# Phase-0 score cross term: transpose moved from TensorE to VectorE block transposes, with the sum on GpSimd

A Trainium2 kernel in raw Bass, reviewed for correctness before it was run.

## The reference

~~~python
import numpy as np
import jax
import jax.numpy as jnp
def _softmax(x, axis=-1):
    return jax.nn.softmax(x, axis=axis)
def _gelu(x):
    return jax.nn.gelu(x, approximate=True)
def _silu(x):
    return jax.nn.silu(x)
def _sigmoid(x):
    return jax.nn.sigmoid(x)
def _layernorm(x, axis=-1, eps=1e-05):
    m = jnp.mean(x, axis=axis, keepdims=True)
    v = jnp.var(x, axis=axis, keepdims=True)
    return (x - m) / jnp.sqrt(v + eps)
def _scatter_add(tgt, idx, src, axis=0):
    return tgt.at[idx].add(src)
def _segment_sum(src, seg, n):
    return jax.ops.segment_sum(src, seg, n)
kernel_name = 'mk_adj_preln_d2_adj_r2_f35004'
def setup_inputs(seed: int=0):
    np.random.seed(seed)
    _w = jnp.asarray
    def _rec_inputs():
        import jax
        import jax.numpy as jnp
        _gk = jax.random.key(seed)
        x = -0.0001538 + 1 * jax.random.normal(jax.random.fold_in(_gk, 1), (128, 64, 384), jnp.float32)
        _w = (1.0 + jnp.arange(64, dtype=jnp.float32)) ** (-0.5)
        _w = _w / _w.mean()
        _pij = jnp.clip(0.0625 * _w[:, None] * _w[None, :], 0.0, 1.0)
        _a = jax.random.uniform(jax.random.fold_in(_gk, 2), (128, 64, 64)) < _pij
        _af = _a.astype(jnp.float32)
        adj = _af
        return (x, adj)
    x, adj = _rec_inputs()
    def _L0_gnn_setup():
        import jax, jax.numpy as jnp
        import numpy as np
        LN_EPS = 1e-12
        def _digcn_forward(hidden_state, adjacency_matrix, Wl, bl, Ws, bs, Wr, br, ln_w, ln_b):
            B, S, D = hidden_state.shape
            temper = jnp.asarray(D, jnp.float32) ** 0.5
            i = jnp.arange(S)
            upper = (i[None, :] > i[:, None]).astype(hidden_state.dtype)
            lower = (i[None, :] < i[:, None]).astype(hidden_state.dtype)
            def layer(h, params):
                wl, b_l, ws, b_s, wr, b_r, g, beta = params
                u = jnp.einsum('bid,bjd->bij', h, h) / temper
                a = jax.nn.softmax(u, axis=-1)
                delta = a * adjacency_matrix
                attn = delta / (jnp.sum(delta, axis=-1, keepdims=True) + 1e-10)
                hl = h @ wl.T + b_l
                hs = h @ ws.T + b_s
                hr = h @ wr.T + b_r
                diag_a = jnp.diagonal(attn, axis1=1, axis2=2)
                ctx = jnp.einsum('bij,bjd->bid', attn * upper, hl) + diag_a[..., None] * hs + jnp.einsum('bij,bjd->bid', attn * lower, hr)
                mean = ctx.mean(-1, keepdims=True)
                var = ctx.var(-1, keepdims=True)
                o = (ctx - mean) / jnp.sqrt(var + LN_EPS) * g + beta
                return (jax.nn.relu(o), None)
            out, _ = jax.lax.scan(layer, hidden_state, (Wl, bl, Ws, bs, Wr, br, ln_w, ln_b))
            return out
        key = jax.random.key(seed)
        ks = jax.random.split(key, 6)
        B, S, D, L = (8, 512, 384, 2)
        scale = (1.0 / D) ** 0.5
        hidden_state = jax.random.normal(ks[0], (B, S, D), jnp.float32)
        adjacency_matrix = (jax.random.uniform(ks[1], (B, S, S)) < 0.05).astype(jnp.float32)
        Wl = jax.random.normal(ks[2], (L, D, D), jnp.float32) * scale
        Ws = jax.random.normal(ks[3], (L, D, D), jnp.float32) * scale
        Wr = jax.random.normal(ks[4], (L, D, D), jnp.float32) * scale
        bl = jnp.zeros((L, D), jnp.float32)
        bs = jnp.zeros((L, D), jnp.float32)
        br = jnp.zeros((L, D), jnp.float32)
        ln_w = jnp.ones((L, D), jnp.float32)
        ln_b = jnp.zeros((L, D), jnp.float32)
        return dict(hidden_state=hidden_state, adjacency_matrix=adjacency_matrix, Wl=Wl, bl=bl, Ws=Ws, bs=bs, Wr=Wr, br=br, ln_w=ln_w, ln_b=ln_b)
    _L0_gnn_all = _L0_gnn_setup()
    _L0_gnn_in = {k: v for k, v in _L0_gnn_all.items() if k in ('Wl', 'bl', 'Ws', 'bs', 'Wr', 'br', 'ln_w', 'ln_b')}
    del _L0_gnn_all
    def _L1_gnn_setup():
        import jax, jax.numpy as jnp
        import numpy as np
        B, L, H = (8, 1024, 384)
        LN_EPS = 1e-12
        key = jax.random.key(seed)
        ks = jax.random.split(key, 10)
        hidden_state = jax.random.normal(ks[0], (B, L, H), dtype=jnp.float32)
        adjacency = jax.random.randint(ks[1], (B, L, L), 0, 2).astype(jnp.float32)
        bound = 1.0 / np.sqrt(H)
        W_left = jax.random.normal(ks[2], (H, H), dtype=jnp.float32) * np.sqrt(2.0 / (H + H))
        b_left = jax.random.uniform(ks[3], (H,), minval=-bound, maxval=bound, dtype=jnp.float32)
        W_self = jax.random.normal(ks[4], (H, H), dtype=jnp.float32) * np.sqrt(2.0 / (H + H))
        b_self = jax.random.uniform(ks[5], (H,), minval=-bound, maxval=bound, dtype=jnp.float32)
        W_right = jax.random.normal(ks[6], (H, H), dtype=jnp.float32) * np.sqrt(2.0 / (H + H))
        b_right = jax.random.uniform(ks[7], (H,), minval=-bound, maxval=bound, dtype=jnp.float32)
        gamma = jnp.ones((H,), dtype=jnp.float32)
        beta = jnp.zeros((H,), dtype=jnp.float32)
        return {'hidden_state': hidden_state, 'adjacency': adjacency, 'W_left': W_left, 'b_left': b_left, 'W_self': W_self, 'b_self': b_self, 'W_right': W_right, 'b_right': b_right, 'gamma': gamma, 'beta': beta}
    _L1_gnn_all = _L1_gnn_setup()
    _L1_gnn_in = {k: v for k, v in _L1_gnn_all.items() if k in ('W_left', 'b_left', 'W_self', 'b_self', 'W_right', 'b_right', 'gamma', 'beta')}
    del _L1_gnn_all
    return {'x': x, 'adj': adj, 'L0_gnn_Wl': _L0_gnn_in['Wl'], 'L0_gnn_bl': _L0_gnn_in['bl'], 'L0_gnn_Ws': _L0_gnn_in['Ws'], 'L0_gnn_bs': _L0_gnn_in['bs'], 'L0_gnn_Wr': _L0_gnn_in['Wr'], 'L0_gnn_br': _L0_gnn_in['br'], 'L0_gnn_ln_w': _L0_gnn_in['ln_w'], 'L0_gnn_ln_b': _L0_gnn_in['ln_b'], 'L1_gnn_W_left': _L1_gnn_in['W_left'], 'L1_gnn_b_left': _L1_gnn_in['b_left'], 'L1_gnn_W_self': _L1_gnn_in['W_self'], 'L1_gnn_b_self': _L1_gnn_in['b_self'], 'L1_gnn_W_right': _L1_gnn_in['W_right'], 'L1_gnn_b_right': _L1_gnn_in['b_right'], 'L1_gnn_gamma': _L1_gnn_in['gamma'], 'L1_gnn_beta': _L1_gnn_in['beta']}
def reference(x, adj, L0_gnn_Wl, L0_gnn_bl, L0_gnn_Ws, L0_gnn_bs, L0_gnn_Wr, L0_gnn_br, L0_gnn_ln_w, L0_gnn_ln_b, L1_gnn_W_left, L1_gnn_b_left, L1_gnn_W_self, L1_gnn_b_self, L1_gnn_W_right, L1_gnn_b_right, L1_gnn_gamma, L1_gnn_beta):
    import jax
    import jax.numpy as jnp
    def _L0_gnn_ref(hidden_state, adjacency_matrix, Wl, bl, Ws, bs, Wr, br, ln_w, ln_b):
        import jax, jax.numpy as jnp
        import numpy as np
        LN_EPS = 1e-12
        def _digcn_forward(hidden_state, adjacency_matrix, Wl, bl, Ws, bs, Wr, br, ln_w, ln_b):
            B, S, D = hidden_state.shape
            temper = jnp.asarray(D, jnp.float32) ** 0.5
            i = jnp.arange(S)
            upper = (i[None, :] > i[:, None]).astype(hidden_state.dtype)
            lower = (i[None, :] < i[:, None]).astype(hidden_state.dtype)
            def layer(h, params):
                wl, b_l, ws, b_s, wr, b_r, g, beta = params
                u = jnp.einsum('bid,bjd->bij', h, h) / temper
                a = jax.nn.softmax(u, axis=-1)
                delta = a * adjacency_matrix
                attn = delta / (jnp.sum(delta, axis=-1, keepdims=True) + 1e-10)
                hl = h @ wl.T + b_l
                hs = h @ ws.T + b_s
                hr = h @ wr.T + b_r
                diag_a = jnp.diagonal(attn, axis1=1, axis2=2)
                ctx = jnp.einsum('bij,bjd->bid', attn * upper, hl) + diag_a[..., None] * hs + jnp.einsum('bij,bjd->bid', attn * lower, hr)
                mean = ctx.mean(-1, keepdims=True)
                var = ctx.var(-1, keepdims=True)
                o = (ctx - mean) / jnp.sqrt(var + LN_EPS) * g + beta
                return (jax.nn.relu(o), None)
            out, _ = jax.lax.scan(layer, hidden_state, (Wl, bl, Ws, bs, Wr, br, ln_w, ln_b))
            return out
        return _digcn_forward(hidden_state, adjacency_matrix, Wl, bl, Ws, bs, Wr, br, ln_w, ln_b)
    def _L1_gnn_ref(hidden_state, adjacency, W_left, b_left, W_self, b_self, W_right, b_right, gamma, beta):
        import jax, jax.numpy as jnp
        import numpy as np
        B, L, H = (8, 1024, 384)
        LN_EPS = 1e-12
        h = hidden_state
        d = h.shape[-1]
        n = h.shape[1]
        u = jnp.einsum('bld,bmd->blm', h, h) / jnp.sqrt(jnp.asarray(d, h.dtype))
        p = jax.nn.softmax(u, axis=-1)
        delta = p * adjacency
        attn = delta / (jnp.sum(delta, axis=2, keepdims=True) + 1e-10)
        h_left = jnp.einsum('bld,ed->ble', h, W_left) + b_left
        h_self = jnp.einsum('bld,ed->ble', h, W_self) + b_self
        h_right = jnp.einsum('bld,ed->ble', h, W_right) + b_right
        i = jnp.arange(n)[:, None]
        j = jnp.arange(n)[None, :]
        attn_left = jnp.where(j > i, attn, 0.0)
        attn_right = jnp.where(j < i, attn, 0.0)
        diag_a = jnp.diagonal(attn, axis1=1, axis2=2)
        ctx = jnp.einsum('blm,bmd->bld', attn_left, h_left) + diag_a[..., None] * h_self + jnp.einsum('blm,bmd->bld', attn_right, h_right)
        mu = jnp.mean(ctx, axis=-1, keepdims=True)
        var = jnp.mean(jnp.square(ctx - mu), axis=-1, keepdims=True)
        o = (ctx - mu) / jnp.sqrt(var + LN_EPS) * gamma + beta
        return jax.nn.relu(o)
    h = jnp.maximum(_layernorm(x, axis=-1), 0.0)
    x = x + _L0_gnn_ref(h, adj, L0_gnn_Wl, L0_gnn_bl, L0_gnn_Ws, L0_gnn_bs, L0_gnn_Wr, L0_gnn_br, L0_gnn_ln_w, L0_gnn_ln_b)
    h = jnp.maximum(_layernorm(x, axis=-1), 0.0)
    x = x + _L1_gnn_ref(h, adj, L1_gnn_W_left, L1_gnn_b_left, L1_gnn_W_self, L1_gnn_b_self, L1_gnn_W_right, L1_gnn_b_right, L1_gnn_gamma, L1_gnn_beta)
    return x
_drawn_inputs = setup_inputs
def setup_inputs(seed=0):
    import zlib
    import numpy as np
    out = dict(_drawn_inputs(seed))
    spreads = {'L0_gnn_bl': (0.0, 0.1),
     'L0_gnn_bs': (0.0, 0.1),
     'L0_gnn_br': (0.0, 0.1),
     'L0_gnn_ln_w': (1.0, 0.2),
     'L0_gnn_ln_b': (0.0, 0.1),
     'L1_gnn_gamma': (1.0, 0.2),
     'L1_gnn_beta': (0.0, 0.1)}
    factors = {'L1_gnn_b_left': 4.665, 'L1_gnn_b_self': 8.0, 'L1_gnn_b_right': 3.238}
    for name, (base, spread) in spreads.items():
        noise = np.random.default_rng([zlib.crc32(name.encode()), seed]).standard_normal(out[name].shape)
        drawn = base * np.exp(spread * noise) if base else spread * noise
        out[name] = jnp.asarray(drawn.astype(out[name].dtype))
    for name, factor in factors.items():
        out[name] = (out[name] * factor).astype(out[name].dtype)
    return out
~~~

## The kernel before

This version passed the check below.

Parts that the change does not touch are left out, as marked.

~~~python
import concourse.bass as bass
from concourse import mybir
from contextlib import ExitStack
F32 = mybir.dt.float32
F32R = mybir.dt.float32r
ALU = mybir.AluOpType
ACT = mybir.ActivationFunctionType
AX = mybir.AxisListType
P = 128
NODES = 64
D = 384
CH = D // P
DX = D + 2
TILES = 64
PAIRS = TILES // 2
PHASES = 3
STEPS = PHASES * PAIRS
SCALE = float(D) ** -0.5
LN_EPS = 1e-5
GNN_EPS = 1e-12
GUARD = 1e-10
WARM_UP = 3
HI, LO = 0, 1
LEFT, RIGHT, SELF = 0, 1, 2
ROW_GAMMA, ROW_BETA, ROW_LEFT, ROW_RIGHT, ROW_SELF = range(5)
PIECES = 3 * CH
Q = 32
QUARTERS = P // Q
RUN = 2 * CH * Q
PASSES = ((HI, HI), (HI, LO), (LO, HI))
HALVES = (slice(0, NODES), slice(NODES, P))
class Step:
    def __init__(self, phase, half, parity):
        self.half, self.parity = half, parity
        self.n = 2 * half + parity
        self.phase = self.n // PAIRS if isinstance(half, int) else phase
        self.g = self.n - PAIRS * self.phase
        self.bounded = self.phase != 1
        self.normal = self.n - (PAIRS if self.phase == 2 else 0)
    def before_bounded(self):
        return self.normal if self.bounded else PAIRS
    def ahead(self, k):
        parity = self.parity + k
        return Step(self.phase, self.half + parity // 2, parity % 2)
    def exists(self):
        return not isinstance(self.n, int) or 0 <= self.n < STEPS
    def tile(self, k):
        return 2 * self.n + k
    def slot(self, k):
        return bass.ds(2 * self.g + k, 1)
def at_least(eng, sem, value):
    if not isinstance(value, int) or value > 0:
        eng.wait_ge(sem, value)
PIECES_IN = {1: 2, PAIRS - 4: 1, PAIRS - 3: 2, PAIRS - 2: 2, PAIRS - 1: 2}
def pieces_of(s):
    if not isinstance(s.n, int) or s.phase + 1 == PHASES or s.g not in PIECES_IN:
        return []
    first = sum(count for g, count in PIECES_IN.items() if g < s.g)
    return [(s.phase + 1, first + i) for i in range(PIECES_IN[s.g])]
def walk(eng, body):
    for phase in range(PHASES):
        first, last = phase * PAIRS // 2, (phase + 1) * PAIRS // 2 - 1
        body(Step(phase, first, 0))
        body(Step(phase, first, 1))
        with eng.Fori(first + 1, last - 1) as half:
            body(Step(phase, half, 0))
            body(Step(phase, half, 1))
        for half in (last - 1, last):
            body(Step(phase, half, 0))
            body(Step(phase, half, 1))
def adj_gnn_program(nc, x, adj, weights, vectors, identity, triangles, out):
    x_pairs = x.rearrange("(g k p) d -> g p k d", k=2, p=P)
    out_pairs = out.rearrange("(g k p) d -> g p k d", k=2, p=P)
    squares = nc.dram_tensor("squares", (2, P, QUARTERS, RUN), F32, kind="Internal").ap()
    ctx = ExitStack()
    with ctx:
        def sb(name, shape, dt=F32):
            return ctx.enter_context(nc.sbuf_tensor(name, shape, dt))
        def bank(name):
            return ctx.enter_context(nc.psum_tensor(name, [P, 512], F32))
        def sem(name):
            return ctx.enter_context(nc.semaphore(name))
# ... lines 83 to 101 left out
        max_bias = sb("max_bias", [P, 2])
        max_diag = sb("max_diag", [P, 2, NODES], F32R)
        same_graph = sb("same_graph", [P, P], F32R)
        total = sb("total", [P, 2, 2])
# ... lines 106 to 119 left out
        ident = ident_r[:, :].bitcast(F32)
        first_raw = rows[:, TILES - PIECES:TILES]
        side_bank = [[bank("left_bank0"), bank("left_bank1")], [bank("right_bank0"), bank("right_bank1")]]
        context_bank = [bank("context_bank0"), bank("context_bank1")]
        score_bank = bank("score_bank")
        edge_bank = bank("edge_bank")
        first_bank = [edge_bank, score_bank]
        max_rows = edge_bank[:, 0:2 * NODES].rearrange("p (k i) -> p k i", k=2)
        score_copy = cross[:, :, 0:NODES]
        scores4 = score_bank[:, :].rearrange("p (k a j) -> p k a j", k=2, a=2)
        source = nodes[:, :].rearrange("p (k d) -> p k d", k=2)
        source_blocks = nodes[:, :].rearrange("p (n q y) -> p q n y", q=QUARTERS, y=Q)
        moved = nodes[:, :].rearrange("p (a e) -> p a e", a=QUARTERS)
        moved_rows = nodes[:, :].rearrange("p (a n r) -> p n a r", a=QUARTERS, r=Q)
        identity_in = sem("identity_in")
        triangles_in = sem("triangles_in")
        piece_in = [sem("piece_in0"), sem("piece_in1")]
        bias_rows_in = [sem("bias_rows_in0"), sem("bias_rows_in1")]
        norm_rows_in = [sem("norm_rows_in0"), sem("norm_rows_in1")]
# ... lines 139 to 157 left out
        squares_out = sem("squares_out")
        nodes_in = sem("nodes_in")
        first_moved = sem("first_moved")
        first_rounded = sem("first_rounded")
        node_hi = sem("node_hi")
        node_lo = sem("node_lo")
        scored = sem("scored")
        cross_copied = sem("cross_copied")
        cross_turned = sem("cross_turned")
        score_summed = sem("score_summed")
        max_done = sem("max_done")
        max_placed = sem("max_placed")
        max_bias_done = sem("max_bias_done")
        max_spread = sem("max_spread")
        total_done = sem("total_done")
        shift_done = sem("shift_done")
        exp_done = sem("exp_done")
        edge_done = sem("edge_done")
        own_done = sem("own_done")
# ... lines 177 to 206 left out
        def _(sp):
# ... lines 208 to 211 left out
            def load_residual(s):
                at_least(sp, post_done, s.tile(0) - 2)
# ... lines 214 to 222 left out
            def load_bias_rows(phase):
                if phase > 1:
                    for side in (LEFT, RIGHT):
                        sp.wait_ge(side_seeded[side], 2 * PAIRS * (phase - 1))
                    sp.wait_ge(self_seeded, 2 * PAIRS * (phase - 1))
                sp.dma_start(vector_rows[:, phase % 2, ROW_LEFT * D:(ROW_SELF + 1) * D].rearrange("p (v d) -> p v d", d=D),
                             vectors[phase, ROW_LEFT:ROW_SELF + 1].partition_broadcast(P)).then_inc(bias_rows_in[phase % 2], 16)
            def load_norm_rows(phase):
                if phase > 1:
                    sp.wait_ge(post_done, 2 * PAIRS * (phase - 1))
                sp.dma_start(vector_rows[:, phase % 2, ROW_GAMMA * D:(ROW_BETA + 1) * D].rearrange("p (v d) -> p v d", d=D),
                             vectors[phase, ROW_GAMMA:ROW_BETA + 1].partition_broadcast(P)).then_inc(norm_rows_in[phase % 2], 16)
            def store(s):
                at_least(sp, post_done, s.tile(2))
# ... lines 237 to 290 left out
            for k in range(2):
                sp.wait_ge(post_done, final.tile(k) + 1)
                sp.dma_start(out_pairs[final.g, :, k], rows[:, 2 * final.g + k]).then_inc(out_written[final.parity], 16)
            sp.wait_ge(out_written[0], 16 * PAIRS // 2)
            sp.wait_ge(out_written[1], 16 * (PAIRS // 2 + 1))
        @block.tensor
        def _(pe):
            def transpose_first(s):
                at_least(pe, score_summed, 2 * s.n)
                for k in range(2):
                    pe.wait_ge(source_ready, s.tile(k) + 1)
                    for c in range(CH):
                        mm = nc.tensor.transpose(first_bank[k][:, c * P:(c + 1) * P], source[:, k, c * P:(c + 1) * P], ident)
                    mm.then_inc(first_moved, 1)
            def scores(s):
                pe.wait_ge(node_hi, s.n + 1)
                pe.wait_ge(node_lo, s.n + 1)
                at_least(pe, score_summed, 2 * s.n)
                for k in range(2):
                    for c in range(CH):
                        t = node_t[:, s.parity, k, c].rearrange("p a r -> p (a r)")
                        mm = nc.tensor.matmul(score_bank[:, k * 256:(k + 1) * 256], t[:, 0:P], t,
                                              start=(k == 0 and c == 0), stop=(c == CH - 1), skip_group_check=True)
                mm.then_inc(scored, 1)
            def turn_cross(s):
                pe.wait_ge(cross_copied, s.n + 1)
                for k in range(2):
                    mm = nc.tensor.matmul(score_bank[:, k * 256:k * 256 + P], cross[:, k], ident_r[:, :],
                                          start=False, stop=True, skip_group_check=True)
                mm.then_inc(cross_turned, 1)
            def spread_max(s):
                pe.wait_ge(max_placed, s.n + 1 - PAIRS)
                nc.tensor.matmul(edge_bank[:, 0:2 * NODES], same_graph[:, :], max_diag[:, :, :].rearrange("p k i -> p (k i)"),
                                 start=True, stop=True).then_inc(max_spread, 1)
            def project(s, k, w, bank, done, within=None):
                for c in range(CH):
                    if c == CH - 1 and within is not None:
                        within()
                    for a, b in PASSES:
                        mm = nc.tensor.matmul(bank[:, 0:D], node_t[:, s.parity, k, c, a], weight[:, s.phase % 2, w, c, b],
                                              start=False, stop=(c, a) == (CH - 1, LO), skip_group_check=True)
                        if (c, a) == (CH - 1, LO):
                            mm.then_inc(done, 1)
            def weights_split(s, k, w):
                if isinstance(s.n, int) and s.g == 0 and k == 0:
                    if s.phase == 0:
                        pe.wait_ge(first_lo[w], CH)
                    else:
                        pe.wait_ge(piece_lo, (s.phase - 1) * PIECES + (w + 1) * CH)
            def project_side(s, k, side, within=None):
                pe.wait_ge(node_hi, s.n + 1)
                pe.wait_ge(node_lo, s.n + 1)
                pe.wait_ge(side_seeded[side], s.tile(k) + 1)
                weights_split(s, k, side)
                project(s, k, side, side_bank[side][k], side_product[side], within=within)
            def project_self(s, k):
                pe.wait_ge(self_seeded, s.tile(k) + 1)
                weights_split(s, k, SELF)
                project(s, k, SELF, context_bank[k], self_product)
            def weigh(s, k):
                pe.wait_ge(attn_hi, s.n + 1)
                pe.wait_ge(attn_lo, s.n + 1)
                pe.wait_ge(self_scaled, s.tile(k) + 1)
                for side in (RIGHT, LEFT):
                    pe.wait_ge(side_hi[side], s.tile(k) + 1)
                    pe.wait_ge(side_lo[side], s.tile(k) + 1)
                    for a, b in PASSES:
                        mm = nc.tensor.matmul(context_bank[k][:, 0:DX], attn_t[:, a, k, 1 - side], side_parts[:, side, b],
                                              start=False, stop=(side == LEFT and a == LO), skip_group_check=True)
                mm.then_inc(context_product, 1)
            def body(s):
                prev, nxt = s.ahead(-1), s.ahead(1)
                project_side(s, 0, RIGHT)
                if prev.exists():
                    weigh(prev, 1)
                project_side(s, 0, LEFT)
                if isinstance(s.n, int) and s.n == 0:
                    transpose_first(nxt)
                project_self(s, 0)
                if nxt.exists():
                    scores(nxt)
                project_side(s, 1, RIGHT)
                if nxt.exists():
                    turn_cross(nxt)
                weigh(s, 0)
                project_side(s, 1, LEFT, within=(lambda: spread_max(nxt)) if nxt.exists() and not nxt.bounded else None)
                project_self(s, 1)
            def open_bank(bank):
                return nc.tensor.matmul(bank[:, :], edge_block[:, 0, 0],
                                        edge_block[:, :, :, :].rearrange("p k u r -> p (k u r)"), start=True, stop=True)
            pe.wait_ge(consts_set, 1)
            for k in range(2):
                open_bank(side_bank[RIGHT][k])
                open_bank(side_bank[LEFT][k])
                mm = open_bank(context_bank[k])
            mm.then_inc(banks_open, 1)
            pe.wait_ge(ident_rounded, 1)
            start = Step(0, 0, 0)
            transpose_first(start)
            scores(start)
            open_bank(edge_bank)
            turn_cross(start)
            walk(pe, body)
            weigh(Step(2, STEPS // 2 - 1, 1), 1)
        @block.scalar
        def _(act):
            def fill_source(s, k):
                if isinstance(s.n, int) and s.n in (1, 2):
                    act.wait_ge(first_moved, 2 * s.n)
                elif isinstance(s.n, int) and s.n == 3:
                    act.wait_ge(nodes_turned, 1)
                elif not isinstance(s.n, int) or s.n > 3:
                    act.wait_ge(node_lo, s.n - 1)
                if s.phase == 1:
                    nc.scalar.activation(source[:, k:k + 1], rows[:, s.slot(k)], ACT.Relu).then_inc(source_ready, 1)
                else:
                    act.wait_ge(in_shift_done, s.normal + 1)
                    nc.scalar.activation(source[:, k:k + 1], rows[:, s.slot(k)], ACT.Relu, bias=in_shift[:, k:k + 1],
                                         scale=in_rstd[:, k:k + 1]).then_inc(source_ready, 1)
            def split_nodes(s):
                act.wait_ge(nodes_in, 16 * QUARTERS * (s.n - 1))
                nc.scalar.activation(node_rows(s, HI), moved_rows, ACT.Copy).then_inc(node_hi, 1)
            def split_first_nodes(s):
                for k in range(2):
                    act.wait_ge(first_moved, s.tile(k) + 1)
                    nc.scalar.activation(node_t[:, s.parity, k, :, HI], first_bank[k][:, 0:D].rearrange("p (c r) -> p c r", c=CH), ACT.Copy)\
                      .then_inc(first_rounded if k == 0 else node_hi, 1)
            def copy_cross(s):
                act.wait_ge(scored, s.n + 1)
                at_least(act, score_summed, 2 * s.n)
                nc.scalar.activation(cross[:, :, :], scores4[:, :, 1, :], ACT.Copy).then_inc(cross_copied, 1)
            def totals(s):
                act.wait_ge(max_bias_done, s.n + 1 - PAIRS)
                act.wait_ge(den_done, s.tile(0) - 2)
                for k in range(2):
                    nc.scalar.activation(score_copy[:, k], score[:, k], ACT.Exp, bias=max_bias[:, k:k + 1], scale=SCALE,
                                         accum_out=total[:, s.parity, k:k + 1]).then_inc(total_done, 1)
            def exponentials(s):
                if not s.bounded:
                    act.wait_ge(shift_done, s.n + 1 - PAIRS)
                    nc.scalar.activation(score[:, :, :], score[:, :, :], ACT.Exp, scale=SCALE).then_inc(exp_done, 2)
                    return
                act.wait_ge(score_summed, 2 * s.n + 2)
                at_least(act, den_done, s.tile(0) - 2)
                for k in range(2):
                    nc.scalar.activation(score[:, k], score[:, k], ACT.Exp, scale=SCALE,
                                         accum_out=total[:, s.parity, k:k + 1]).then_inc(exp_done, 1)
            def split_edges(s):
                act.wait_ge(blocks_placed, s.n + 1)
                at_least(act, context_product, s.tile(0))
                nc.scalar.activation(attn_t[:, HI].rearrange("p k u r -> p (k u r)"), edge_block[:, :, :, :].rearrange("p k u r -> p (k u r)"),
                                     ACT.Copy).then_inc(attn_hi, 1)
            def bias_row_here(s, k, w):
                if isinstance(s.n, int) and s.g == 0 and k == 0:
                    act.wait_ge(first_bias_in[w] if s.phase == 0 else bias_rows_in[s.phase % 2], 16)
            def seed_side(s, k, side):
                bias_row_here(s, k, side)
                at_least(act, side_lo[side], s.tile(k) - 1)
                nc.scalar.activation(side_bank[side][k][:, 0:D], vector_row(s.phase, ROW_LEFT + side), ACT.Copy)\
                  .then_inc(side_seeded[side], 1)
            def split_side(s, k, side):
                act.wait_ge(side_product[side], s.tile(k) + 1)
                at_least(act, context_product, s.tile(k))
                nc.scalar.activation(side_parts[:, side, HI, 0:D], side_bank[side][k][:, 0:D], ACT.Copy).then_inc(side_hi[side], 1)
            def seed_self(s, k):
                bias_row_here(s, k, SELF)
                at_least(act, centred, s.tile(k) - 1)
                nc.scalar.activation(context_bank[k][:, 0:DX], vector_row(s.phase, ROW_SELF, 2), ACT.Copy)\
                  .then_inc(self_seeded, 1)
            def scale_self(s, k):
                act.wait_ge(self_product, s.tile(k) + 1)
# ... lines 462 to 464 left out
            def split_piece(phase, i):
                n = (phase - 1) * PIECES + i
                act.wait_ge(piece_in[n % 2], 16 * (n // 2 + 1))
                nc.scalar.activation(piece_part(phase, i, HI), piece[:, n % 2], ACT.Copy).then_inc(piece_hi, 1)
            def split_first(w):
                act.wait_ge(first_in[w], 16)
                for i in range(w * CH, (w + 1) * CH):
                    nc.scalar.activation(piece_part(0, i, HI), first_raw[:, i], ACT.Copy).then_inc(first_hi[w], 1)
            def first_step(s):
                nxt, second, third = s.ahead(1), s.ahead(2), s.ahead(3)
# ... lines 475 to 534 left out
            act.wait_ge(identity_in, 16)
            nc.scalar.activation(ident_r[:, :], context[:, 0, 0:P], ACT.Copy).then_inc(ident_rounded, 1)
            start = Step(0, 0, 0)
            fill_source(start, 0)
# ... lines 539 to 552 left out
        def _(dve):
            def input_stats(s, k):
                if s.phase == 0:
                    dve.wait_ge(x_in[s.parity], 16 * (s.half + 1))
                at_least(dve, in_rstd_done, s.normal)
                nc.vector.bn_stats(in_stats[:, k], rows[:, s.slot(k)]).then_inc(in_stats_raw, 1)
# ... lines 559 to 562 left out
            def input_shift(s):
                dve.wait_ge(in_rstd_done, s.normal + 1)
                at_least(dve, source_ready, s.tile(0))
                nc.vector.scalar_tensor_tensor(in_shift[:, :], in_moments[:, :, 0], -1.0, in_rstd[:, :],
                                               ALU.mult, ALU.mult).then_inc(in_shift_done, 1)
            def turn_nodes(s):
                dve.wait_ge(source_ready, s.tile(2))
# ... lines 570 to 574 left out
            def split_first_nodes(s):
                for k in range(2):
                    if k == 0:
                        dve.wait_ge(first_rounded, s.n + 1)
                    else:
                        dve.wait_ge(node_hi, s.n + 1)
                    mm = nc.vector.tensor_tensor(node_t[:, s.parity, k, :, LO],
                                                 first_bank[k][:, 0:D].rearrange("p (c r) -> p c r", c=CH),
                                                 node_t[:, s.parity, k, :, HI].bitcast(F32), ALU.subtract)
                mm.then_inc(node_lo, 1)
            def sum_scores(s):
                dve.wait_ge(cross_turned, s.n + 1)
                for h, half in enumerate(HALVES):
                    nc.vector.tensor_tensor(score[half], scores4[half, :, 0, h * NODES:(h + 1) * NODES],
                                            cross[half, :, h * NODES:(h + 1) * NODES].bitcast(F32),
                                            ALU.add).then_inc(score_summed, 1)
            def row_maximum(s):
                dve.wait_ge(score_summed, 2 * s.n + 2)
                nc.vector.tensor_reduce(row_max[:, :], score[:, :, :], op=ALU.max, axis=AX.X).then_inc(max_done, 1)
            def place_max(s):
                dve.wait_ge(max_done, s.n + 1 - PAIRS)
                nc.vector.tensor_tensor(max_diag[:, :, :], tri[:, 4:5, :].to_broadcast([P, 2, NODES]),
                                        row_max[:, :].bitcast(F32).unsqueeze(2).to_broadcast([P, 2, NODES]), ALU.mult).then_inc(max_placed, 1)
                nc.vector.scalar_tensor_tensor(max_bias[:, :], row_max[:, :].bitcast(F32), 2 * SCALE, minus_half[:, :],
                                               ALU.mult, ALU.mult).then_inc(max_bias_done, 1)
            def shift_scores(s):
                dve.wait_ge(max_spread, s.n + 1 - PAIRS)
                dve.wait_ge(total_done, 2 * (s.n + 1 - PAIRS))
                nc.vector.tensor_tensor(score[:, :, :], score[:, :, :], max_rows, ALU.subtract).then_inc(shift_done, 1)
            def mask_edges(s):
# ... lines 605 to 609 left out
            def denominator(s, k):
                dve.wait_ge(context_product, s.tile(k) + 1)
                dve.wait_ge(exp_done, 2 * s.n + 2)
                at_least(dve, den_sq_done, s.n)
                nc.vector.scalar_tensor_tensor(den[:, k:k + 1], total[:, s.parity, k:k + 1], GUARD, context_bank[k][:, D:D + 1],
                                               ALU.mult, ALU.add).then_inc(den_done, 1)
            def diagonal(s):
                dve.wait_ge(own_done, s.n + 1)
                nc.vector.tensor_reduce(diag[:, s.parity], own_edge[:, :, :], op=ALU.add, axis=AX.X).then_inc(diag_done, 1)
            def squared_denominator(s):
                dve.wait_ge(den_done, s.tile(2))
# ... lines 621 to 633 left out
            def split_side(s, k, side):
                dve.wait_ge(side_hi[side], s.tile(k) + 1)
                nc.vector.tensor_tensor(side_parts[:, side, LO, 0:D], side_bank[side][k][:, 0:D],
                                        side_parts[:, side, HI, 0:D].bitcast(F32), ALU.subtract).then_inc(side_lo[side], 1)
            def context_stats(s, k):
                dve.wait_ge(context_product, s.tile(k) + 1)
                nc.vector.bn_stats(stats[:, k], context_bank[k][:, 0:D]).then_inc(stats_done, 1)
            def gather_moments(s, k):
                dve.wait_ge(stats_done, s.tile(k) + 1)
                nc.vector.memset(gate[:, 2 + k:3 + k], 0.0)
                nc.vector.bn_aggr(moments[:, k], stats[:, k]).then_inc(moments_done, 1)
            def spreads(s):
                dve.wait_ge(moments_done, s.tile(2))
                dve.wait_ge(den_sq_done, s.n + 1)
                nc.vector.scalar_tensor_tensor(spread[:, :], den_sq[:, :], GNN_EPS, moments[:, :, 1],
                                               ALU.mult, ALU.add).then_inc(spread_done, 1)
            def centre(s, k):
                if isinstance(s.n, int) and s.g == 0:
                    dve.wait_ge(norm_rows_in[s.phase % 2], 16 * (s.phase // 2 + 1))
                dve.wait_ge(moments_done, s.tile(k) + 1)
                at_least(dve, post_done, s.tile(k) - 1)
# ... lines 655 to 657 left out
            def norm(s, k):
                dve.wait_ge(rstd_done, s.n + 1)
                dve.wait_ge(centred, s.tile(k) + 1)
                to, done = (rows[:, s.slot(k)], post_done) if s.phase == 0 else (context[:, k:k + 1], normed)
                nc.vector.scalar_tensor_tensor(to, context[:, k:k + 1], rstd[:, k:k + 1],
                                               vector_row(s.phase, ROW_BETA).unsqueeze(1),
                                               ALU.mult, ALU.add).then_inc(done, 1)
            def residual(s, k):
                dve.wait_ge(normed, s.tile(k) + 1 - 2 * PAIRS)
                if s.phase == 1:
                    dve.wait_ge(residual_in[s.parity], 16 * (s.half + 1 - PAIRS // 2))
                nc.vector.scalar_tensor_tensor(rows[:, s.slot(k)], context[:, k:k + 1], 0.0, rows[:, s.slot(k)], ALU.max, ALU.add).then_inc(post_done, 1)
            def gather_stats(s):
                for k in range(2):
                    input_stats(s, k)
                    gather_input(s, k)
            def first_step(s):
                nxt, second, third, fourth = s.ahead(1), s.ahead(2), s.ahead(3), s.ahead(4)
                diagonal(s)
                split_first_nodes(nxt)
                split_side(s, 0, RIGHT)
                gather_stats(second)
                split_side(s, 0, LEFT)
                split_edges(s)
                input_shift(second)
                sum_scores(nxt)
                turn_nodes(second)
                split_side(s, 1, RIGHT)
                gather_stats(third)
                context_stats(s, 0)
                denominator(s, 0)
                mask_edges(nxt)
                input_shift(third)
                gather_moments(s, 0)
                turn_nodes(third)
                centre(s, 0)
                split_side(s, 1, LEFT)
                gather_stats(fourth)
                input_shift(fourth)
            def body(s):
                if isinstance(s.n, int) and s.n == 0:
                    return first_step(s)
                prev, nxt, third, fourth = s.ahead(-1), s.ahead(1), s.ahead(3), s.ahead(4)
                diagonal(s)
                if nxt.exists():
# ... lines 703 to 711 left out
                if third.exists():
                    turn_nodes(third)
                split_side(s, 0, LEFT)
                split_edges(s)
                if prev.exists():
                    centre(prev, 1)
                if fourth.exists() and fourth.bounded:
                    input_stats(fourth, 0)
                    input_stats(fourth, 1)
                if prev.exists():
                    norm(prev, 0)
                if nxt.exists():
                    sum_scores(nxt)
                if nxt.exists() and not nxt.bounded:
                    row_maximum(nxt)
                    place_max(nxt)
                if fourth.exists() and fourth.bounded:
                    gather_input(fourth, 0)
                    gather_input(fourth, 1)
                if prev.exists() and prev.phase > 0:
                    residual(prev, 0)
                split_side(s, 1, RIGHT)
                if prev.exists():
                    norm(prev, 1)
                context_stats(s, 0)
                denominator(s, 0)
                if nxt.exists() and nxt.bounded:
                    mask_edges(nxt)
                gather_moments(s, 0)
                if fourth.exists() and fourth.bounded:
                    input_shift(fourth)
                if nxt.exists() and not nxt.bounded:
                    shift_scores(nxt)
                if prev.exists() and prev.phase > 0:
                    residual(prev, 1)
                centre(s, 0)
                if nxt.exists() and not nxt.bounded:
                    mask_edges(nxt)
                split_side(s, 1, LEFT)
            start = Step(0, 0, 0)
            nc.vector.memset(edge_block[:, :, :, :], 0.0)
            for h, half in enumerate(HALVES):
                nc.vector.memset(same_graph[half, half].bitcast(F32), 1.0)
                nc.vector.memset(same_graph[half, HALVES[1 - h]].bitcast(F32), 0.0)
            nc.vector.memset(side_parts[:, :, HI, D:D + 1].bitcast(F32), 1.0)
            nc.vector.memset(side_parts[:, :, LO, D:D + 1].bitcast(F32), 0.0)
# ... lines 758 to 760 left out
            nc.vector.memset(minus_half[:, :], -0.5)
            nc.vector.memset(ln_eps[:, :], LN_EPS).then_inc(consts_set, 1)
            gather_stats(start)
            input_shift(start)
            gather_stats(start.ahead(1))
            split_first_nodes(start)
            input_shift(start.ahead(1))
            split_first(RIGHT)
            split_first(LEFT)
            sum_scores(start)
            mask_edges(start)
            split_first(SELF)
            walk(dve, body)
            final = Step(2, STEPS // 2 - 1, 1)
            context_stats(final, 1)
            denominator(final, 1)
            gather_moments(final, 1)
            squared_denominator(final)
            spreads(final)
            centre(final, 1)
            for k in range(2):
                norm(final, k)
                residual(final, k)
        @block.gpsimd
        def _(pool):
            def input_rstd(s):
                pool.wait_ge(in_stats_done, 2 * s.normal + 2)
                at_least(pool, source_ready, s.tile(0))
                nc.gpsimd.tensor_tensor(in_spread[:, :], in_moments[:, :, 1], ln_eps[:, :], ALU.add).then_inc(in_spread_done, 1)
                pool.wait_ge(in_spread_done, s.normal + 1)
                nc.gpsimd.tensor_tensor(in_rstd[:, :], in_spread[:, :], minus_half[:, :], ALU.pow).then_inc(in_rstd_done, 1)
            def output_rstd(s):
                pool.wait_ge(spread_done, s.n + 1)
                nc.gpsimd.tensor_tensor(rstd[:, :], spread[:, :], minus_half[:, :], ALU.pow).then_inc(rstd_done, 1)
            def place_edges(s):
                pool.wait_ge(edge_done, s.n + 1)
                at_least(pool, diag_done, s.n)
                nc.gpsimd.tensor_tensor(own_edge[:, :, :], edge[:, :, :], tri[:, 4:5, :].to_broadcast([P, 2, NODES]), ALU.mult)\
                  .then_inc(own_done, 1)
                at_least(pool, attn_lo, s.n)
                nc.gpsimd.tensor_tensor(edge_block[:, :, :, :].rearrange("p k u (h j) -> p k (u h) j", h=2),
                                        edge[:, :, :].unsqueeze(2).to_broadcast([P, 2, 4, NODES]),
                                        tri[:, 0:4, :].unsqueeze(1).to_broadcast([P, 2, 4, NODES]), ALU.mult).then_inc(blocks_placed, 1)
            def split_piece(phase, i):
                n = (phase - 1) * PIECES + i
                pool.wait_ge(piece_hi, n + 1)
                nc.gpsimd.tensor_tensor(piece_part(phase, i, LO), piece[:, n % 2], piece_part(phase, i, HI).bitcast(F32),
                                        ALU.subtract).then_inc(piece_lo, 1)
            def first_step(s):
                input_rstd(s.ahead(2))
                input_rstd(s.ahead(3))
                place_edges(s.ahead(1))
                input_rstd(s.ahead(4))
            def body(s):
                if isinstance(s.n, int) and s.n == 0:
                    return first_step(s)
                prev, nxt, fourth = s.ahead(-1), s.ahead(1), s.ahead(4)
                pieces = pieces_of(s)
                if prev.exists():
                    output_rstd(prev)
                if fourth.exists() and fourth.bounded:
                    input_rstd(fourth)
                if len(pieces) > 0:
                    split_piece(*pieces[0])
                if len(pieces) > 1:
                    split_piece(*pieces[1])
                if nxt.exists():
                    place_edges(nxt)
            pool.wait_ge(consts_set, 1)
            start = Step(0, 0, 0)
            input_rstd(start)
            input_rstd(start.ahead(1))
            pool.wait_ge(triangles_in, 16)
            place_edges(start)
            walk(pool, body)
            output_rstd(Step(2, STEPS // 2 - 1, 1))
def kernel(**inputs):
    import numpy as np
    import concourse.bacc as bacc
    from concourse.bass_utils import run_bass_kernel_spmd
    given = {name: np.asarray(value) for name, value in inputs.items()}
    def layer(kind, name):
        return [given["L0_gnn_" + kind[0]][0], given["L0_gnn_" + kind[0]][1], given["L1_gnn_" + kind[1]]][name]
    matrices = [[layer(kind, n) for kind in (("Wl", "W_left"), ("Wr", "W_right"), ("Ws", "W_self"))] for n in range(PHASES)]
    rows = [[layer(kind, n) for kind in (("ln_w", "gamma"), ("ln_b", "beta"), ("bl", "b_left"), ("br", "b_right"), ("bs", "b_self"))]
            for n in range(PHASES)]
    below = np.tril(np.ones((NODES, NODES), np.float32), -1)
    empty = np.zeros_like(below)
    own = np.eye(NODES, dtype=np.float32)
    triangles = [np.stack(t, axis=1) for t in ([below.T, empty, below, empty, own], [empty, below.T, empty, below, own])]
    arrays = {
        "x": np.ascontiguousarray(given["x"].reshape(TILES * P, D)),
        "adj": np.ascontiguousarray(given["adj"].transpose(0, 2, 1).reshape(TILES, P, NODES).transpose(1, 0, 2)),
        "weights": np.ascontiguousarray(np.stack([np.stack([m.T.reshape(CH, P, D) for m in ms]) for ms in matrices])
                                        .reshape(PHASES, 3 * CH, P, D)),
# ... lines 856 to 860 left out
    aps = [nc.dram_tensor(name, a.shape, mybir.dt.from_np(a.dtype), kind="ExternalInput").ap() for name, a in arrays.items()]
    out = nc.dram_tensor("out", (TILES * P, D), F32, kind="ExternalOutput").ap()
# ... lines 863 to 866 left out
~~~

## The change

In phase 0 the transposed cross term of the hi/lo score product no longer goes through a TensorE matmul with the identity. VectorE transposes the two 64-row diagonal blocks straight out of `score_bank` in 32×32 squares. It first transposes every square in place and then rewrites the off-diagonal squares in their swapped quadrants. GpSimd adds ScalarE's copy of the untransposed term, and `sum_scores` adds that sum to the hi·hi product. The scratch reuses `own_edge` and half of `cross`, while phases 1 and 2 keep the matmul route.

~~~diff
--- before.py
+++ after.py
@@ -35,8 +35,9 @@
         self.n = 2 * half + parity
         self.phase = self.n // PAIRS if isinstance(half, int) else phase
         self.g = self.n - PAIRS * self.phase
         self.bounded = self.phase != 1
+        self.squared = self.phase == 0
         self.normal = self.n - (PAIRS if self.phase == 2 else 0)
     def before_bounded(self):
         return self.normal if self.bounded else PAIRS
     def ahead(self, k):
@@ -125,8 +126,10 @@
         edge_bank = bank("edge_bank")
         first_bank = [edge_bank, score_bank]
         max_rows = edge_bank[:, 0:2 * NODES].rearrange("p (k i) -> p k i", k=2)
         score_copy = cross[:, :, 0:NODES]
+        cross_upper = cross[:, 0, :].rearrange("p (k j) -> p k j", k=2)
+        cross_lower = own_edge[:, :, :]
         scores4 = score_bank[:, :].rearrange("p (k a j) -> p k a j", k=2, a=2)
         source = nodes[:, :].rearrange("p (k d) -> p k d", k=2)
         source_blocks = nodes[:, :].rearrange("p (n q y) -> p q n y", q=QUARTERS, y=Q)
         moved = nodes[:, :].rearrange("p (a e) -> p a e", a=QUARTERS)
@@ -163,8 +166,11 @@
         node_lo = sem("node_lo")
         scored = sem("scored")
         cross_copied = sem("cross_copied")
         cross_turned = sem("cross_turned")
+        squares_turned = sem("squares_turned")
+        lower_turned = sem("lower_turned")
+        cross_added = sem("cross_added")
         score_summed = sem("score_summed")
         max_done = sem("max_done")
         max_placed = sem("max_placed")
         max_bias_done = sem("max_bias_done")
@@ -312,9 +318,9 @@
                         mm = nc.tensor.matmul(score_bank[:, k * 256:(k + 1) * 256], t[:, 0:P], t,
                                               start=(k == 0 and c == 0), stop=(c == CH - 1), skip_group_check=True)
                 mm.then_inc(scored, 1)
             def turn_cross(s):
-                pe.wait_ge(cross_copied, s.n + 1)
+                pe.wait_ge(cross_copied, 2 * s.n + 2)
                 for k in range(2):
                     mm = nc.tensor.matmul(score_bank[:, k * 256:k * 256 + P], cross[:, k], ident_r[:, :],
                                           start=False, stop=True, skip_group_check=True)
                 mm.then_inc(cross_turned, 1)
@@ -369,9 +375,9 @@
                 project_self(s, 0)
                 if nxt.exists():
                     scores(nxt)
                 project_side(s, 1, RIGHT)
-                if nxt.exists():
+                if nxt.exists() and not nxt.squared:
                     turn_cross(nxt)
                 weigh(s, 0)
                 project_side(s, 1, LEFT, within=(lambda: spread_max(nxt)) if nxt.exists() and not nxt.bounded else None)
                 project_self(s, 1)
@@ -388,9 +394,8 @@
             start = Step(0, 0, 0)
             transpose_first(start)
             scores(start)
             open_bank(edge_bank)
-            turn_cross(start)
             walk(pe, body)
             weigh(Step(2, STEPS // 2 - 1, 1), 1)
         @block.scalar
         def _(act):
@@ -417,9 +422,13 @@
                       .then_inc(first_rounded if k == 0 else node_hi, 1)
             def copy_cross(s):
                 act.wait_ge(scored, s.n + 1)
                 at_least(act, score_summed, 2 * s.n)
-                nc.scalar.activation(cross[:, :, :], scores4[:, :, 1, :], ACT.Copy).then_inc(cross_copied, 1)
+                if not s.squared:
+                    nc.scalar.activation(cross[:, :, :], scores4[:, :, 1, :], ACT.Copy).then_inc(cross_copied, 2)
+                    return
+                for h, half in enumerate(HALVES):
+                    nc.scalar.activation(cross_upper[half], scores4[half, :, 1, h * NODES:(h + 1) * NODES], ACT.Copy).then_inc(cross_copied, 1)
             def totals(s):
                 act.wait_ge(max_bias_done, s.n + 1 - PAIRS)
                 act.wait_ge(den_done, s.tile(0) - 2)
                 for k in range(2):
@@ -581,14 +590,28 @@
                     mm = nc.vector.tensor_tensor(node_t[:, s.parity, k, :, LO],
                                                  first_bank[k][:, 0:D].rearrange("p (c r) -> p c r", c=CH),
                                                  node_t[:, s.parity, k, :, HI].bitcast(F32), ALU.subtract)
                 mm.then_inc(node_lo, 1)
+            def turn_cross(s):
+                dve.wait_ge(cross_copied, 2 * s.n + 2)
+                for h, half in enumerate(HALVES):
+                    mm = nc.vector.transpose(cross_lower[half], scores4[half, :, 1, h * NODES:(h + 1) * NODES])
+                mm.then_inc(squares_turned, 1)
+                dve.wait_ge(squares_turned, s.n + 1)
+                for q in range(QUARTERS):
+                    to, side, at = q ^ 1, q % 2, q // 2 * NODES
+                    mm = nc.vector.transpose(cross_lower[to * Q:(to + 1) * Q, :, side * Q:(side + 1) * Q],
+                                             scores4[q * Q:(q + 1) * Q, :, 1, at + (1 - side) * Q:at + (2 - side) * Q])
+                mm.then_inc(lower_turned, 1)
             def sum_scores(s):
-                dve.wait_ge(cross_turned, s.n + 1)
+                if s.squared:
+                    dve.wait_ge(cross_added, s.n + 1)
+                else:
+                    dve.wait_ge(cross_turned, s.n + 1 - PAIRS)
                 for h, half in enumerate(HALVES):
+                    other = cross_lower[half] if s.squared else cross[half, :, h * NODES:(h + 1) * NODES].bitcast(F32)
                     nc.vector.tensor_tensor(score[half], scores4[half, :, 0, h * NODES:(h + 1) * NODES],
-                                            cross[half, :, h * NODES:(h + 1) * NODES].bitcast(F32),
-                                            ALU.add).then_inc(score_summed, 1)
+                                            other, ALU.add).then_inc(score_summed, 1)
             def row_maximum(s):
                 dve.wait_ge(score_summed, 2 * s.n + 2)
                 nc.vector.tensor_reduce(row_max[:, :], score[:, :, :], op=ALU.max, axis=AX.X).then_inc(max_done, 1)
             def place_max(s):
@@ -679,10 +702,11 @@
                 gather_stats(second)
                 split_side(s, 0, LEFT)
                 split_edges(s)
                 input_shift(second)
+                turn_cross(nxt)
+                turn_nodes(second)
                 sum_scores(nxt)
-                turn_nodes(second)
                 split_side(s, 1, RIGHT)
                 gather_stats(third)
                 context_stats(s, 0)
                 denominator(s, 0)
@@ -719,9 +743,11 @@
                     input_stats(fourth, 0)
                     input_stats(fourth, 1)
                 if prev.exists():
                     norm(prev, 0)
-                if nxt.exists():
+                if nxt.exists() and nxt.squared:
+                    turn_cross(nxt)
+                if nxt.exists() and not nxt.squared:
                     sum_scores(nxt)
                 if nxt.exists() and not nxt.bounded:
                     row_maximum(nxt)
                     place_max(nxt)
@@ -730,8 +756,10 @@
                     gather_input(fourth, 1)
                 if prev.exists() and prev.phase > 0:
                     residual(prev, 0)
                 split_side(s, 1, RIGHT)
+                if nxt.exists() and nxt.squared:
+                    sum_scores(nxt)
                 if prev.exists():
                     norm(prev, 1)
                 context_stats(s, 0)
                 denominator(s, 0)
@@ -766,8 +794,9 @@
             split_first_nodes(start)
             input_shift(start.ahead(1))
             split_first(RIGHT)
             split_first(LEFT)
+            turn_cross(start)
             sum_scores(start)
             mask_edges(start)
             split_first(SELF)
             walk(dve, body)
@@ -788,8 +817,11 @@
                 at_least(pool, source_ready, s.tile(0))
                 nc.gpsimd.tensor_tensor(in_spread[:, :], in_moments[:, :, 1], ln_eps[:, :], ALU.add).then_inc(in_spread_done, 1)
                 pool.wait_ge(in_spread_done, s.normal + 1)
                 nc.gpsimd.tensor_tensor(in_rstd[:, :], in_spread[:, :], minus_half[:, :], ALU.pow).then_inc(in_rstd_done, 1)
+            def add_cross(s):
+                pool.wait_ge(lower_turned, s.n + 1)
+                nc.gpsimd.tensor_tensor(cross_lower, cross_lower, cross_upper.bitcast(F32), ALU.add).then_inc(cross_added, 1)
             def output_rstd(s):
                 pool.wait_ge(spread_done, s.n + 1)
                 nc.gpsimd.tensor_tensor(rstd[:, :], spread[:, :], minus_half[:, :], ALU.pow).then_inc(rstd_done, 1)
             def place_edges(s):
@@ -808,8 +840,9 @@
                                         ALU.subtract).then_inc(piece_lo, 1)
             def first_step(s):
                 input_rstd(s.ahead(2))
                 input_rstd(s.ahead(3))
+                add_cross(s.ahead(1))
                 place_edges(s.ahead(1))
                 input_rstd(s.ahead(4))
             def body(s):
                 if isinstance(s.n, int) and s.n == 0:
@@ -819,8 +852,10 @@
                 if prev.exists():
                     output_rstd(prev)
                 if fourth.exists() and fourth.bounded:
                     input_rstd(fourth)
+                if nxt.exists() and nxt.squared:
+                    add_cross(nxt)
                 if len(pieces) > 0:
                     split_piece(*pieces[0])
                 if len(pieces) > 1:
                     split_piece(*pieces[1])
@@ -830,8 +865,9 @@
             start = Step(0, 0, 0)
             input_rstd(start)
             input_rstd(start.ahead(1))
             pool.wait_ge(triangles_in, 16)
+            add_cross(start)
             place_edges(start)
             walk(pool, body)
             output_rstd(Step(2, STEPS // 2 - 1, 1))
 def kernel(**inputs):
~~~

## The check

The check is the build for the chip, then a run in the instruction-level simulator with its race detector on. The run must end, and the outputs must be finite and agree with the reference within bounds. The ways it can end:

A. it passes
B. a data race: two accesses to the same memory (SBUF, PSUM or DRAM) that nothing orders, a PSUM bank conflict among them
C. a semaphore race: a wait that different increments can meet, or an increment or clear that is not ordered with a wait and can change what the wait sees
D. deadlock or hang: instructions wait on each other for ever, whether the build finds the cycle, the simulator stops, or the run times out
E. NaN or inf turns up in an output or on the way
F. wrong values: finite, but they differ from the reference by more than the check allows
G. a read of memory that was never written or still holds another tile's data, or an access out of bounds
H. the build refuses the kernel: no space, an operand or instruction that the hardware rules do not allow, or a check of the builder such as low-precision accumulation
I. the chip stops the program with an error

## The review, before the run

**Block arithmetic: safe.** The skill's VectorE page says the transpose works in 32×32 squares only. The first pass is therefore right on the diagonal squares, and the second must swap the other two.
- q=0 reads rows 0–31, columns 32–63, and writes partitions 32–63, columns 0–31.
- q=1 does the reverse. q=2 and q=3 repeat this with `at` = 64.
- The overwrite of the first pass is fenced by `dve.wait_ge(squares_turned, s.n + 1)`.

**PSUM `score_bank`: safe.** ScalarE's two copies finish before VectorE reads, by `cross_copied >= 2n+2`. The next PE write waits on `score_summed`.

**`own_edge` as scratch: safe.**
- `diagonal(s)` has waited for `own_done`, and `turn_cross(nxt)` comes after its `diag_done`: ScalarE waits for `diag_done` in `scale_self(s, 0)`, ahead of `copy_cross(nxt)`, whose `cross_copied` `turn_cross(nxt)` waits for.
- `place_edges(nxt)` waits for `edge_done`, which follows `sum_scores(nxt)`.

**`cross_upper`: safe.** The next `copy_cross` waits on `score_summed`, which follows `cross_added`.

**Counts: safe.**
- `cross_copied` gains two per step in every phase.
- `cross_turned` starts at n=32, and its wait is `s.n + 1 - PAIRS` = 1 there.
- `squares_turned`, `lower_turned` and `cross_added` each gain one for n = 0..31.

**General `body`: no cycle.** GpSimd runs `input_rstd(fourth)` before `add_cross(nxt)`. VectorE runs `gather_input(fourth, …)` before the moved `sum_scores(nxt)`, so the statistics arrive first.

**`first_step`: a cycle.** GpSimd issues:
1. `input_rstd(s.ahead(2))`
2. `input_rstd(s.ahead(3))`
3. `add_cross(s.ahead(1))`

The second call has n=3. Its line `pool.wait_ge(in_stats_done, 2 * s.normal + 2)` needs 8.

VectorE's `gather_stats` calls give two each. `start` and `start.ahead(1)` run before the walk, and `gather_stats(second)` runs in `first_step`, making 6. The two that reach 8 come from `gather_stats(third)`.

VectorE's new order is `turn_cross(nxt)`, `turn_nodes(second)`, `sum_scores(nxt)`, `split_side(s, 1, RIGHT)`, `gather_stats(third)`. For n=1, `sum_scores` now executes `dve.wait_ge(cross_added, s.n + 1)`, which needs 2. `add_cross(start)` gave 1. The second increment is `add_cross(s.ahead(1))`, queued behind the blocked `input_rstd`.

VectorE therefore waits for GpSimd's second `cross_added`, while GpSimd waits for VectorE's seventh and eighth `in_stats_done`. Both queues are in order and nobody else raises either semaphore.

The old version escaped because `sum_scores(nxt)` waited on PE. GpSimd's next item, `place_edges(s.ahead(1))`, needed `mask_edges(nxt)`, which follows `gather_stats(third)`. Putting `add_cross(s.ahead(1))` ahead of `input_rstd(s.ahead(3))` would remove the cycle.

**Second suspicion: prologue order of `edge_block`.** `open_bank(edge_bank)` reads `edge_block` after `scores(start)`. Formerly `turn_cross(start)` followed it on PE. Its `cross_turned` increment led through `sum_scores`, the exponentials and `edge_done` to GpSimd's write of `edge_block` in `place_edges(start)`.

With that matmul gone, the shown chain starts at `scored`, raised before `open_bank(edge_bank)`. Nothing shown orders the read before the write. Part of ScalarE's prologue is left out, so this is less certain than the cycle. If the race detector stops at the first unordered pair, it would report this earlier, because `place_edges(start)` runs before the cycle closes.

**Numerics and dtypes.** The transposed term is now unrounded fp32, which can only help. The transposes read fp32 PSUM and appear to write fp32 SBUF. Input and output quadrants differ in the second pass, a small build risk. GpSimd touches SBUF only.

**Least trust:** GpSimd's `first_step` order against VectorE's.

Chances: A 2%, B 30%, C 1%, D 62%, E 1%, F 1%, G 1%, H 2%, I 0%.

Forecast: D

## The result

The version failed with a data race.

~~~text
RaceCondition: Single-core race (core 0)
WRITE(edge_block) without proper synchronization with prior op READ(edge_block) which is PE instruction #19, but this WRITE is only synchronized with PE instructions through #18.
Prior Instruction I-571 :  PE Matmult out=[dt.float32@edge_bank_set:[[512, 128], [1, 512]]] in=[dt.float32@edge_block_set:[[512, 128], [1, 512]], dt.float32@edge_block_set:[[512, 128], [1, 128]]] start_tensor_calc=True stop_tensor_calc=True tile_size=(128, 128) tile_position=(0, 0) 
Current Instruction I-7154 :  PL TensorTensor out=[dt.float32@edge_block_set:[[512, 128], [1, 512]]] in=[dt.float32@edge_set:[[128, 128], [64, 2], [0, 4], [1, 64]], dt.float32@tri_set:[[320, 128], [0, 2], [1, 256]]] op=AluOpType.mult  update:S[blocks_placed]++1
~~~

## The repair

A later version passed the same check. Against the failing version:

~~~diff
--- before.py
+++ after.py
@@ -388,19 +388,18 @@
             for k in range(2):
                 open_bank(side_bank[RIGHT][k])
                 open_bank(side_bank[LEFT][k])
                 mm = open_bank(context_bank[k])
             mm.then_inc(banks_open, 1)
             pe.wait_ge(ident_rounded, 1)
             start = Step(0, 0, 0)
             transpose_first(start)
             scores(start)
-            open_bank(edge_bank)
             walk(pe, body)
             weigh(Step(2, STEPS // 2 - 1, 1), 1)
         @block.scalar
         def _(act):
             def fill_source(s, k):
                 if isinstance(s.n, int) and s.n in (1, 2):
                     act.wait_ge(first_moved, 2 * s.n)
                 elif isinstance(s.n, int) and s.n == 3:
                     act.wait_ge(nodes_turned, 1)
@@ -834,20 +833,20 @@
                                         edge[:, :, :].unsqueeze(2).to_broadcast([P, 2, 4, NODES]),
                                         tri[:, 0:4, :].unsqueeze(1).to_broadcast([P, 2, 4, NODES]), ALU.mult).then_inc(blocks_placed, 1)
             def split_piece(phase, i):
                 n = (phase - 1) * PIECES + i
                 pool.wait_ge(piece_hi, n + 1)
                 nc.gpsimd.tensor_tensor(piece_part(phase, i, LO), piece[:, n % 2], piece_part(phase, i, HI).bitcast(F32),
                                         ALU.subtract).then_inc(piece_lo, 1)
             def first_step(s):
                 input_rstd(s.ahead(2))
+                add_cross(s.ahead(1))
                 input_rstd(s.ahead(3))
-                add_cross(s.ahead(1))
                 place_edges(s.ahead(1))
                 input_rstd(s.ahead(4))
             def body(s):
                 if isinstance(s.n, int) and s.n == 0:
                     return first_step(s)
                 prev, nxt, fourth = s.ahead(-1), s.ahead(1), s.ahead(4)
                 pieces = pieces_of(s)
                 if prev.exists():
                     output_rstd(prev)
~~~

## Which parts matter

Each of these was run through the same check:

- only the part of the repair at lines 397 to 397 (from `open_bank(edge_bank)`) of the failing version: deadlocked ("DeadlockException: Deadlock detected! / simulate(): machine quiescent with 31 timeline(s) still parked — deadlock: /   core 0 I-3332: parked on DeviceAcquire { device: Engine { engine: Activation, component: WAIT_STAGE }, role: OTHER, parts: DeviceParts { mask: 65535, mode: 0 } }")
- only the part of the repair at lines 843 to 844 (from `input_rstd(s.ahead(3))`) of the failing version: failed with a data race, as before

## Why

**The fault.** The change deletes `turn_cross(start)` from the PE prologue but leaves `open_bank(edge_bank)` in place. That matmul reads `edge_block` as both operands and carries no `then_inc`.

In the old version the next PE instructions were the matmuls of `turn_cross(start)`, ending in `mm.then_inc(cross_turned, 1)`. `sum_scores(start)` waited on `cross_turned`. After it came `score_summed`, the exponentials, `edge_done`, and `pool.wait_ge(edge_done, s.n + 1)` in `place_edges(start)`. That chain ran through a PE instruction later than the read, so it ordered GpSimd's write of `edge_block` after it.

In the new version `sum_scores(start)` waits on `cross_added`. `add_cross(start)` waits on `lower_turned`, VectorE's `turn_cross(start)` waits on `cross_copied`, and `copy_cross` waits on `scored`. The last matmul of `scores(start)` raises `scored`, and `open_bank(edge_bank)` comes after it.

**The numbers in the message.** Counting PE matmuls and transposes from 1, the prologue has 6 in the `open_bank` loop, 6 in `transpose_first(start)` and 6 in `scores(start)`. Number 18 raises `scored`, and number 19 is `open_bank(edge_bank)`. The tool says the read is "PE instruction #19" and the write is "only synchronized with PE instructions through #18".

The write must be `place_edges(start)`, GpSimd's first write of `edge_block`. A later `place_edges` would follow scores that PE computes inside the walk, beyond number 19.

**The second fault, hidden behind the first.** In `first_step`, GpSimd's code order is `input_rstd(s.ahead(3))`, then `add_cross(s.ahead(1))`. VectorE's code order is `sum_scores(nxt)`, then `gather_stats(third)`. GpSimd's first item needs `in_stats_done` at 8, and only 6 are raised before `gather_stats(third)`. VectorE's first item needs `cross_added` at 2, and only `add_cross(start)` has raised it. Each engine waits at its first item for the other's second. `place_edges(start)` runs before `first_step`, so the race is reported first.

**The repair.** Removing `open_bank(edge_bank)` removes the unordered read, so it cures the race rather than quieting the check. No shown reader needs the values it wrote. `transpose_first` and `spread_max` write the columns of `edge_bank` that are read later.

Moving `add_cross(s.ahead(1))` ahead of `input_rstd(s.ahead(3))` has nothing to do with the race. Run alone, it failed with the race as before. It breaks the cycle: VectorE gets its `cross_added`, goes on to `gather_stats(third)`, and that releases `input_rstd(s.ahead(3))`.

Removing the bank opening alone gave a deadlock. Both parts are therefore needed, one for each fault.

**Not settled.** The printed deadlock text names only a parked Activation instruction, not the GpSimd–VectorE pair. The cycle is read from the code and supported by the full repair passing. The lines that raise `in_stats_done` are left out, as is the purpose of `open_bank(edge_bank)`. Keeping that matmul and adding an increment with a GpSimd wait was not run.

## On a chip

By the tool's message and the code shown, nothing orders the write after the read on a chip either. Harm looks unlikely: PE has no wait between `scores(start)` and `open_bank(edge_bank)`, the write comes several cross-engine steps later, and no shown reader uses that matmul's result. The chip outcome was not run; the separate wait cycle in `first_step` would, by the code, leave both engines waiting for ever.

## The review in hindsight

The review named the actual cause under "Second suspicion": the missing `turn_cross(start)`, the chain that now starts at `scored`, and the unordered read and write of `edge_block`. It chose D all the same and gave B 30%.

The step that went wrong is the weighing. The review wrote that the race detector, if it stops at the first unordered pair, "would report this earlier, because `place_edges(start)` runs before the cycle closes", then ranked the later fault higher, having called the race less certain than the cycle. With that order granted, the forecast turned on whether the race was real, and 30% was too low.

The doubt about ScalarE's left-out prologue was fair, but it could have been narrowed. The PE block is printed in full. `open_bank(edge_bank)` has no increment, and the next PE increment is `side_product` inside the walk. Only a wait on that or on a later PE increment, somewhere in left-out lines that run ahead of `place_edges(start)`, could have closed the gap. Counting 6 + 6 + 6 matmuls and transposes places the read directly after the `scored` increment, in line with the order the review gave.

The cycle itself was not imagined. With the bank opening removed, the version deadlocked, and the reorder the review proposed is the second part of the repair that passed.

## What to carry to other kernels

When an instruction that raises a semaphore is removed or moved to another engine, list every earlier instruction on the old engine whose reads or writes that semaphore also covered. For another engine's access to come after an instruction without its own increment, such as `open_bank(edge_bank)`, a later increment on that instruction's queue has to be waited for; check too that this increment cannot fire before the instruction has completed. When a wait moves to a new producer, compare the code order of both in-order queues, special first trips included. Where two faults are found, ask which one the run reaches first.
